# A change to a kernel

A Trainium2 kernel in raw Bass. Each change is traced through the code before it is run; then its result is given, and at the end why.

## The inputs

From the reference program:

~~~python
kernel_name = 'mk_decoder_postln_d4_seqx_r4_d8b339'
~~~

The reference program's inputs, by name, type and shape:

~~~text
x: float32 [2, 1024, 256]
ctx_1024: float32 [2, 77, 256]
mask_BxSxS2_ik1: int32 [2, 1024, 77]
mask_BxSxS2_if1: int32 [2, 1024, 77]
L0_attn_Wq: float32 [256, 256]
L0_attn_bq: float32 [256]
L0_attn_Wdown: float32 [256, 64]
L0_attn_bdown: float32 [64]
L0_attn_Wup: float32 [64, 512]
L0_attn_bup: float32 [512]
L0_attn_Wout: float32 [256, 256]
L0_attn_bout: float32 [256]
L0_xattn_Wq: float32 [256, 256]
L0_xattn_bq: float32 [256]
L0_xattn_Wk: float32 [256, 256]
L0_xattn_bk: float32 [256]
L0_xattn_Wv: float32 [256, 256]
L0_xattn_bv: float32 [256]
L0_xattn_Wo: float32 [256, 256]
L0_xattn_bo: float32 [256]
L0_ffn_w_gate: float32 [1024, 256]
L0_ffn_w_up: float32 [1024, 256]
L0_ffn_w_down: float32 [256, 1024]
L1_attn_wq: float32 [256, 256]
L1_attn_w_down: float32 [256, 128]
L1_attn_wk_up: float32 [128, 256]
L1_attn_wv_up: float32 [128, 256]
L1_attn_wo: float32 [256, 256]
L1_xattn_hW: float32 [256, 256]
L1_xattn_hb: float32 [256]
L1_xattn_cW: float32 [256, 256]
L1_xattn_cb: float32 [256]
L1_xattn_qW: float32 [256, 256]
L1_xattn_qb: float32 [256]
L1_xattn_kW: float32 [256, 256]
L1_xattn_kb: float32 [256]
L1_xattn_vW: float32 [256, 256]
L1_xattn_vb: float32 [256]
L1_xattn_oW: float32 [256, 256]
L1_xattn_ob: float32 [256]
L1_ffn_wr: float32 [256, 8]
L1_ffn_br: float32 [8]
L1_ffn_w1: float32 [8, 256, 1024]
L1_ffn_b1: float32 [8, 1024]
L1_ffn_w2: float32 [8, 1024, 256]
L1_ffn_b2: float32 [8, 256]
L2_attn_Wq: float32 [1024, 256]
L2_attn_Wk: float32 [1024, 256]
L2_attn_Wv: float32 [1024, 256]
L2_attn_Wo: float32 [256, 1024]
L2_attn_Wg: float32 [1024, 256]
L2_attn_Wog: float32 [1024, 256]
L2_attn_Wd: float32 [16, 256]
L2_attn_bd: float32 [16]
L2_attn_norm_w: float32 [1024]
L2_xattn_Wq: float32 [256, 256]
L2_xattn_bq: float32 [256]
L2_ffn_Wr: float32 [256, 8]
L2_ffn_W1: float32 [8, 256, 1024]
L2_ffn_W2: float32 [8, 1024, 256]
L3_attn_Wq: float32 [1024, 256]
L3_attn_Wk: float32 [1024, 256]
L3_attn_Wv: float32 [1024, 256]
L3_attn_Wo: float32 [256, 1024]
L3_attn_bo: float32 [256]
L3_xattn_Wq: float32 [256, 256]
L3_xattn_bq: float32 [256]
L3_xattn_Wk: float32 [256, 256]
L3_xattn_bk: float32 [256]
L3_xattn_Wv: float32 [256, 256]
L3_xattn_bv: float32 [256]
L3_xattn_Wo: float32 [256, 256]
L3_xattn_bo: float32 [256]
L3_ffn_w1: float32 [1024, 256]
L3_ffn_b1: float32 [1024]
L3_ffn_w2: float32 [256, 1024]
L3_ffn_b2: float32 [256]
~~~

## The kernel

This version passes the check below. Parts that the changes do not touch are left out, as marked.

~~~python
from contextlib import ExitStack
import numpy as np
import concourse.bass as bass
from concourse import mybir
F32 = mybir.dt.float32
BF16 = mybir.dt.bfloat16
I32 = mybir.dt.int32
ALU = mybir.AluOpType
ACT = mybir.ActivationFunctionType
X_AXIS = mybir.AxisListType.X
P = 128
B, T, D = 2, 1024, 256
N = B * T
KT = D // P
CW = 512
NCH = N // CW
S2 = 77
H = 16
DH = D // H
G = 4
NG = H // G
TT = T // P
MASKED = -1.0e30
class Mem:
# ... lines 25 to 33 left out
    def sb(self, name, shape, dt=F32):
        return self.ctx.enter_context(self.nc.sbuf_tensor(f"{self.name}_{name}", shape, dt))
    def ps(self, name, shape, dt=F32):
        return self.ctx.enter_context(self.nc.psum_tensor(f"{self.name}_{name}", shape, dt))
    def sem(self, name):
        self.sems.append(self.nc.alloc_semaphore(f"{self.name}_{name}"))
        return self.sems[-1]
def over(ap, n):
    return ap.unsqueeze(1).broadcast_to([ap.shape[0], n, ap.shape[1]])
def along(ap, n):
    return ap.unsqueeze(2).broadcast_to([ap.shape[0], ap.shape[1], n])
class Core:
    def __init__(self, nc, A):
        self.nc, self.A = nc, A
        sb = nc.alloc_sbuf_tensor
        self.xT = sb("xT", [P, KT, N], F32)
        self.yT = sb("yT", [P, KT, N], F32)
        self.ident = sb("ident", [P, P], F32)
# ... lines 52 to 58 stand in the diff
        self.ones_set = nc.alloc_semaphore("core_set")
        self.ln = {n: nc.alloc_semaphore(f"ln_{n}") for n in
                   ("mean_summed", "centred", "squared", "var_summed", "root", "rstd", "normed")}
        self.ln_calls = 0
def load_stage(nc, core):
    A = core.A
    with nc.Block() as block:
        @block.sync
# ... lines 67 to 79 stand in the diff
    core.ln_calls += 1
    yT, xT = core.yT, core.xT
    PAIR = 2
    with Mem(nc, f"ln{core.ln_calls}") as m:
# ... lines 84 to 88 left out
        block = m.ctx.enter_context(nc.Block())
        @block.tensor
        def _(pe):
            with pe.Fori(0, NCH // PAIR) as i:
                for u in range(PAIR):
                    pe.wait_ge(s["centred"], base + i * PAIR)
# ... lines 95 to 98 left out
                for u in range(PAIR):
                    pe.wait_ge(s["squared"], base + i * PAIR + u + 1)
                    pe.wait_ge(s["root"], base + i * PAIR)
# ... lines 102 to 106 left out
        def _(act):
            with act.Fori(0, NCH // PAIR) as i:
# ... lines 109 to 113 left out
                for u in range(PAIR):
                    act.wait_ge(s["var_summed"], base + i * PAIR + u + 1)
                    act.wait_ge(s["rstd"], base + i * PAIR)
                    nc.scalar.activation(root[:, u, :], var[:, u, :], ACT.Sqrt,
                                         bias=core.eps[:]).then_inc(s["root"], 1)
        @block.vector
        def _(dve):
            with dve.Fori(0, NCH // PAIR) as i:
                for u in range(PAIR):
                    cols = bass.ds(i * PAIR * CW + u * CW, CW)
# ... lines 124 to 126 left out
                for u in range(PAIR):
                    cols = bass.ds(i * PAIR * CW + u * CW, CW)
# ... lines 129 to 134 left out
def store_stage(nc, core):
    stored = nc.alloc_semaphore("result_stored")
    with nc.Block() as block:
        @block.sync
        def _(sp):
            sp.dma_start(core.A["out"], core.xT[:]).then_inc(stored, 16)
            sp.wait_ge(stored, 16)
def paged_attention_stage(nc, core):
    A = core.A
    xT, yT = core.xT, core.yT
# ... lines 145 to 150 left out
    STEPS = [(tc, gt) for tc in range(T // CW) for gt in range(TT) if gt * P < (tc + 1) * CW]
# ... lines 152 to 157 left out
    parts_dram = [nc.dram_tensor(f"{name}_{n}_parts", (NP3, NI, G * DH, T), BF16, kind="Internal").ap() for n in "qk"]
    neg_dram = nc.dram_tensor(f"{name}_neg_dram", (NP3, G * T), BF16, kind="Internal").ap()
    den_dram = nc.dram_tensor(f"{name}_den_dram", (G, T), F32, kind="Internal").ap()
    inv_dram = nc.dram_tensor(f"{name}_inv_dram", (G, T), F32, kind="Internal").ap()
    with ExitStack() as both:
        v_all = both.enter_context(nc.sbuf_tensor(f"{name}_v_all", [P, NI, TT, P], F32))
        with Mem(nc, name + "_qkv") as m:
# ... lines 165 to 171 left out
            full = m.sb("full", [P, 2, T])
# ... lines 173 to 175 left out
            Y = [m.ps(f"Y{n}", [P, 2, 2, CW]) for n in range(2)]
            loaded, unit_mm, lat_ready, v_copied = m.sem("loaded"), m.sem("unit_mm"), m.sem("lat_ready"), m.sem("v_copied")
# ... lines 178 to 331 left out
                def load(it, par):
                    for stack, which in ((Q, 0), (K, 1)):
                        for n, part in enumerate(PARTS[which]):
                            src = parts_dram[which][part:part + 1, bass.ds(it, 1), :, :].rearrange("c i (j d) t -> (c i d) j t", d=DH)
                            sp.dma_start(stack[n * DH:(n + 1) * DH, par, :, :], src).then_inc(stack_loaded[par], 16)
# ... lines 337 to 350 left out
                def step(it, half, par, first, last):
                    sp.wait_ge(neg_copied, it + 1)
                    sp.dma_start(neg_dram.rearrange("c (x n) -> (c x) n", n=P), negT[:]).then_inc(neg_out, 16)
                    sp.wait_ge(neg_out, it * 16 + 16)
                    sp.dma_start(Q[KP:KP + NP3, par, :, :].rearrange("p j t -> p (j t)"), neg_dram).then_inc(neg_in, 16)
                    if not first:
                        if not last:
                            sp.wait_ge(scores_mm, it * NE)
                            load(it + 1, 1 - par)
                        invert_denominators(it - 1)
# ... lines 361 to 504 left out
                def step(it, half, par, first, last):
                    if not last:
                        for n, unit in enumerate(UNITS):
                            maximum(it + 1, n, unit)
                            if n == NU // 2 and not first:
                                invert(it - 1)
                        split(it + 1)
                    else:
                        invert(it - 1)
# ... lines 514 to 528 left out
                def step(it, half, par, first, last):
                    if not first:
                        pool.wait_ge(pv_mm, it * NQ)
                    nc.gpsimd.tensor_copy(v[par][:], v_all[:, bass.ds(it, 1), :, :].rearrange("p o t n -> p (o t) n")).then_inc(v_staged, 1)
                    if not first:
                        norm(it - 1)
# ... lines 535 to 537 left out
    A = core.A
    xT, yT = core.xT, core.yT
# ... lines 540 to 563 left out
        mx = m.sb("mx", [P, H])
# ... lines 565 to 575 left out
            m.sem(n) for n in ("loaded", "staged", "q_mm", "lat_ready", "kv_mm", "biased", "turned_c", "turned_s", "rotated",
                               "prod_done", "sc_done", "max_done", "centred", "exp_done", "den_done", "den_inv", "pv_prod",
                               "pv_sum", "o_ready", "oT_mm", "oT_ready", "out_mm", "added")]
        block = m.ctx.enter_context(nc.Block())
        STATIC = [(wq, "wq"), (wdown, "wdown"), (bdown, "bdown"), (wup, "wup"), (wout, "wout"), (bout, "bout"),
                  (bq, "bq"), (bup, "bup"), (cos, "cos"), (sin, "sin")]
        ALL = 16 * len(STATIC)
        @block.sync
        def _(sp):
            for dst, src in STATIC:
                sp.dma_start(dst[:], A[f"L0_attn_{src}"]).then_inc(loaded, 16)
# ... lines 587 to 725 left out
    A = core.A
    xT, yT = core.xT, core.yT
# ... lines 728 to 741 left out
        mx = m.sb("mx", [P, B, SUB])
# ... lines 743 to 751 left out
        t_ps = [m.ps(f"t_ps{u}", [P, CW]) for u in range(B)]
        (loaded, ctx_mm, ctx_ready, kv_mm, k_ready, v_ready, keep_set, fill_set, h_mm, h_ready, q_mm, q_ready, s_mm, kept,
         filled, max_done, centred, exp_done, den_done, den_inv, p_ready, p_turned, pT_ready, o_mm, o_ready, out_mm, added) = [
            m.sem(n) for n in ("loaded", "ctx_mm", "ctx_ready", "kv_mm", "k_ready", "v_ready", "keep_set", "fill_set", "h_mm",
                               "h_ready", "q_mm", "q_ready", "s_mm", "kept", "filled", "max_done", "centred", "exp_done",
                               "den_done", "den_inv", "p_ready", "p_turned", "pT_ready", "o_mm", "o_ready", "out_mm", "added")]
        block = m.ctx.enter_context(nc.Block())
        ALL = 16 * (len(names) + 1 + masked)
        @block.sync
        def _(sp):
            sp.dma_start(ctxT[:], A["ctxT"]).then_inc(loaded, 16)
            for n in names:
                sp.dma_start(wt[n][:], A[f"{name}_{n}"]).then_inc(loaded, 16)
            if masked:
                sp.dma_start(mask_i[:], A[f"{name}_mask"]).then_inc(loaded, 16)
# ... lines 767 to 907 left out
    A = core.A
    xT, yT = core.xT, core.yT
# ... lines 910 to 912 left out
    R = G * NG
# ... lines 914 to 931 left out
        mx = m.sb("mx", [P, R])
# ... lines 933 to 937 left out
        t_ps = m.ps("t_ps", [P, HALF, P])
# ... lines 939 to 944 left out
        block = m.ctx.enter_context(nc.Block())
        STATIC = [(wq, "qw"), (bq, "qb"), (wk, "kw"), (bk, "kb"), (wv, "vw"), (bv, "vb"), (wo, "ow"), (bo, "ob"), (mask_i, "mask")]
        ALL = 16 * (len(STATIC) + 1)
        @block.sync
        def _(sp):
            sp.dma_start(ctxT[:], A["ctxT"]).then_inc(loaded, 16)
            for dst, src in STATIC:
                sp.dma_start(dst[:], A[f"{name}_{src}"]).then_inc(loaded, 16)
# ... lines 953 to 1098 left out
    A = core.A
    xT, yT = core.xT, core.yT
    F = 1024
    FT = F // P
    NT = N // P
# ... lines 1104 to 1129 left out
        g_ps = m.ps("g_ps", [P, F])
        u_ps = m.ps("u_ps", [P, F])
        h_ps = m.ps("h_ps", [P, FT, P], BF16)
# ... lines 1133 to 1138 left out
        block = m.ctx.enter_context(nc.Block())
        W = [(wg, "gw"), (wu, "uw"), (wd, "dw")]
        @block.sync
        def _(sp):
            for n, (_, src) in enumerate(W):
                sp.wait_ge(s["w_mult"], n)
                sp.dma_start(w32[:], A[f"L0_ffn_{src}"]).then_inc(s["w_loaded"], 16)
# ... lines 1146 to 1227 left out
            def step(n, p):
                stage(n + 1)
                sigmoid(n, p)
                quant_x(n + 1)
                quant_h(n)
# ... lines 1233 to 1314 left out
def float_ffn_stage(nc, core):
    A = core.A
    xT, yT = core.xT, core.yT
    F = 1024
    FT = F // P
    NF = FT // 2
# ... lines 1321 to 1323 left out
    with Mem(nc, "L3_ffn") as m:
        w1 = m.sb("w1", [P, KT, F])
        b1 = m.sb("b1", [P, FT])
        w2f = m.sb("w2f", [P, FT * D])
        w2 = m.sb("w2", [P, FT * D], BF16)
        b2 = m.sb("b2", [P, KT])
# ... lines 1330 to 1338 left out
        h_ps = [m.ps(f"h_ps{n}", [P, 2, CW]) for n in range(2)]
        y_ps = m.ps("y_ps", [P, KT, CW])
        names = ("loaded", "w_done", "h_mm", "relu_done", "hq_done", "y_mm", "y_read", "q_step", "added")
        s = {n: m.sem(n) for n in names}
        block = m.ctx.enter_context(nc.Block())
        STATIC = [(w1, "w1"), (b1, "b1"), (w2f, "w2"), (b2, "b2")]
        @block.sync
        def _(sp):
            for dst, src in STATIC:
                sp.dma_start(dst[:], A[f"L3_ffn_{src}"]).then_inc(s["loaded"], 16)
# ... lines 1349 to 1368 left out
        def _(act):
            act.wait_ge(s["loaded"], 16 * len(STATIC))
            with act.Fori(0, NCH) as i:
                for f in range(NF):
                    act.wait_ge(s["h_mm"], i * NF + f + 1)
                    act.wait_ge(s["hq_done"], i * NF + f - 1) if f >= 2 else act.wait_ge(s["hq_done"], i * NF)
                    for r in range(2):
                        last = nc.scalar.activation(h[:, f % 2, r * CW:(r + 1) * CW], h_ps[f % 2][:, r, :], ACT.Relu,
                                                    bias=b1[:, 2 * f + r:2 * f + r + 1])
                    last.then_inc(s["relu_done"], 1)
        @block.vector
        def _(dve):
# ... lines 1381 to 1390 left out
            def chain(start):
                seen = [0]
                def count(ins):
# ... lines 1394 to 1398 left out
            count, seen = chain(0)
# ... lines 1400 to 1402 left out
            W_STEPS = seen[0]
            PER = 5 * NF + 7
            with dve.Fori(0, NCH) as i:
                count, seen = chain(i * PER + W_STEPS)
# ... lines 1407 to 1413 left out
                cols = bass.ds(i * CW, CW)
                dve.wait_ge(s["y_mm"], i + 1)
# ... lines 1416 to 1418 left out
                last = round_to(y[:], ym[:], ov[:], y[:], LO, LO_MIN, LO_MAX, True, count)
                last.then_inc(s["added"], 1)
                dve.wait_ge(s["added"], 2 * i + 1)
                nc.vector.tensor_tensor(yT[:, :, cols], xT[:, :, cols], y[:].rearrange("p (k n) -> p k n", k=KT),
                                        ALU.add).then_inc(s["added"], 1)
                dve.wait_ge(s["added"], 2 * i + 2)
                assert seen[0] == PER, seen[0]
E_ = 8
NT = N // P
def router_scores(nc, pe, core, wr, r_ps, done):
    for n in range(NT):
        for kt in range(KT):
            mm = nc.tensor.matmul(r_ps[:, n * E_:(n + 1) * E_], core.xT[:, kt, n * P:(n + 1) * P], wr[:, kt, :],
                                  start=kt == 0, stop=kt == KT - 1)
    mm.then_inc(done, 1)
def first_greatest(nc, step, src, first, mx, tmp, out):
    step(nc.vector.tensor_reduce(mx, src, X_AXIS, ALU.max))
    step(nc.vector.tensor_tensor(tmp, src, along(mx, E_), ALU.is_equal))
# ... lines 1437 to 1547 stand in the diff
        wr = m.sb("wr", [P, KT, E_])
        br = m.sb("br", [P, E_])
        first = m.sb("first", [P, E_])
        sc = m.sb("sc", [P, NT, E_])
        tmp = m.sb("tmp", [P, NT, E_])
        hot = m.sb("hot", [P, NT, E_])
        mx = m.sb("mx", [P, NT])
# ... lines 1555 to 1560 stand in the diff
        @block.sync
        def _(sp):
# ... lines 1563 to 1579 stand in the diff
            def step(ins):
# ... lines 1581 to 1597 stand in the diff
        sel = m.sb("sel", [E_, P])
        same = m.sb("same", [P, P])
        digits = m.sb("digits", [P, len(SHIFTS)], I32)
        pr = m.sb("pr", [P, NT, E_])
        p2 = m.sb("p2", [P, NT, E_])
        tmp = m.sb("tmp", [P, NT, E_])
        hot1, hot2 = m.sb("hot1", [P, NT, E_]), m.sb("hot2", [P, NT, E_])
        mx = m.sb("mx", [P, NT])
        gT = m.sb("gT", [E_, N])
        g = m.sb("g", [P, N])
        hit = m.sb("hit", [P, N])
        rank = m.sb("rank", [P, N])
        low = m.sb("low", [P, 1], I32)
        cand = m.sb("cand", [P, 1], I32)
        digit = m.sb("digit", [P, 1], I32)
        cnt = m.sb("cnt", [P, 1])
        enough = m.sb("enough", [P, 1])
# ... lines 1615 to 1631 stand in the diff
            router_scores(nc, pe, core, wr, r_ps, r_mm)
            pe.wait_ge(g_ready, 1)
            for n in range(NT):
                mm = nc.tensor.transpose(g_ps[0:E_, n * P:(n + 1) * P], p2[:, n, :], core.ident[:])
            mm.then_inc(g_mm, 1)
            pe.wait_ge(gT_ready, 1)
            for c in range(NCH):
                mm = nc.tensor.matmul(g_ps[:, c * CW:(c + 1) * CW], sel[:], gT[:, c * CW:(c + 1) * CW], start=True, stop=True)
            mm.then_inc(rep_mm, 1)
# ... lines 1641 to 1646 stand in the diff
            nc.scalar.activation(pr[:], pr[:], ACT.Exp).then_inc(exp_done, 1)
        @block.vector
        def _(dve):
            steps = [0]
            def step(ins):
                steps[0] += 1
                ins.then_inc(r_step, 1)
                dve.wait_ge(r_step, steps[0])
            V = nc.vector
            dve.wait_ge(loaded, 16 * len(STATIC))
# ... lines 1657 to 1659 left out
            V.tensor_tensor(pr[:], r3, along(mx[:], E_), ALU.subtract).then_inc(exp_in, 1)
# ... lines 1661 to 1670 left out
            V.memset(low[:], 0).then_inc(g_ready, 1)
            dve.wait_ge(g_ready, 1)
            dve.wait_ge(g_mm, 1)
            V.tensor_copy(gT[:], g_ps[0:E_, :]).then_inc(gT_ready, 1)
            dve.wait_ge(rep_mm, 1)
            step(V.tensor_copy(g[:], g_ps[:]))
            for d, shift in enumerate(SHIFTS):
# ... lines 1678 to 1680 left out
                V.tensor_scalar(enough[:], cnt[:], float(CAP), None, ALU.is_ge).then_inc(counted, 1)
# ... lines 1682 to 1687 left out
            step(V.tensor_reduce(cnt[:], hit[:], X_AXIS, ALU.add))
            step(V.tensor_scalar(cnt[:], cnt[:], -1.0, float(CAP), ALU.mult, ALU.add))
            step(V.tensor_tensor(hit[:], g[:], hit[:], ALU.mult))
            step(V.tensor_scalar(rank[:], g[:], thr, None, ALU.is_equal))
# ... lines 1692 to 1704 stand in the diff
CH = T // P
def decay_stage(nc, core):
    A = core.A
    with Mem(nc, "decay") as m:
        wd = m.sb("wd", [P, KT, HL])
        bd = m.sb("bd", [HL, 1])
        ones = m.sb("ones", [HL, P])
# ... lines 1712 to 1714 left out
        t_ps = m.ps("t_ps", [P, NT * HL])
        loaded, z_mm, step_, abs_done, log_done, summed, stored, t_mm, tok_ready = [m.sem(n) for n in (
            "loaded", "z_mm", "step", "abs_done", "log_done", "summed", "stored", "t_mm", "tok_ready")]
        block = m.ctx.enter_context(nc.Block())
        @block.sync
        def _(sp):
            sp.dma_start(wd[:], A["L2_attn_wd"]).then_inc(loaded, 16)
            sp.dma_start(bd[:], A["L2_attn_bd"]).then_inc(loaded, 16)
            sp.wait_ge(summed, NT)
            sp.dma_start(core.decays, z[:]).then_inc(stored, 16)
            sp.wait_ge(stored, 16)
# ... lines 1726 to 1738 left out
        def _(act):
            act.wait_ge(step_, 2)
            nc.scalar.activation(az[:], z[:], ACT.Abs).then_inc(abs_done, 1)
            act.wait_ge(abs_done, 1)
            nc.scalar.activation(az[:], az[:], ACT.Exp, scale=-1.0).then_inc(abs_done, 1)
            act.wait_ge(abs_done, 2)
            nc.scalar.activation(az[:], az[:], ACT.Ln, bias=core.one[0:HL, :]).then_inc(log_done, 1)
# ... lines 1746 to 1762 left out
def linear_attention_stage(nc, core, name, decay):
    A = core.A
    xT, yT = core.xT, core.yT
    NW = 5 if decay else 3
    with Mem(nc, name) as m:
# ... lines 1768 to 1783 left out
        X = [m.ps(f"X{n}", [P, CH, P]) for n in range(4)]
# ... lines 1785 to 1789 left out
            gate = m.sb("gate", [P, T])
# ... lines 1791 to 1794 left out
            gate = m.sb("gate", [P, T])
# ... lines 1796 to 1802 left out
            count_ = m.sb("count", [P, CH])
        loaded, w_loaded, d_loaded = m.sem("loaded"), m.sem("w_loaded"), m.sem("d_loaded")
        pe_done, act_done, dve_done = m.sem("products"), m.sem("activated"), m.sem("vectored")
        set_, batch_in, batch_out, final, cleared = m.sem("set"), m.sem("batch_in"), m.sem("batch_out"), m.sem("final"), m.sem("cleared")
        block = m.ctx.enter_context(nc.Block())
# ... lines 1808 to 2099 left out
    A = core.A
    xT, yT = core.xT, core.yT
# ... lines 2102 to 2109 left out
        same = m.sb("same", [P, VW])
        tri = m.sb("tri", [P, P])
        ones = m.sb("ones", [P, P])
# ... lines 2113 to 2133 left out
        mm = {n: m.sem(f"{n}_mm") for n, _, _ in JOBS}
        read = {n: m.sem(f"{n}_read") for n, _, _ in JOBS}
        loaded, set_, w_loaded = m.sem("loaded"), m.sem("set"), [m.sem("w0_loaded"), m.sem("w1_loaded")]
        k_copied, q_squared = m.sem("k_copied"), m.sem("q_squared")
        rooted, inverted, q_scaled, stated = m.sem("rooted"), m.sem("inverted"), m.sem("q_scaled"), m.sem("stated")
        scale_mul, rd_ready, v_summed, y_mm, y_added, st_step = m.sem("scale_mul"), m.sem("rd_ready"), m.sem("v_summed"), m.sem("y_mm"), m.sem("y_added"), m.sem("st_step")
        block = m.ctx.enter_context(nc.Block())
# ... lines 2141 to 2159 left out
            def weights(par, hp):
                sp.dma_start(w[par][:].rearrange("p k r n -> p (k r n)"),
                             A[f"{name}_w"][bass.ds(hp, 1), :, :].rearrange("o p n -> p (o n)")).then_inc(w_loaded[par], 16)
# ... lines 2163 to 2365 left out
        def _(pool):
            pool.wait_ge(set_, 1)
            for n in range(2):
                nc.gpsimd.memset(vacc[n][:], 0.0).then_inc(scale_mul, 1)
            pool.wait_ge(scale_mul, 2)
            def turn(n, half, par, b, has_next, has_this, has_last):
                if has_next:
                    o = 1 - par
                    pool.wait_ge(read["v"], n + 2)
                    past(pool, mm["o1"], n)
                    for c in range(1, CH):
                        if c > 1:
                            pool.wait_ge(v_summed, (n + 1) * (CH - 1) + c - 1)
                        nc.gpsimd.tensor_tensor(vacc[o][:, c, :], vacc[o][:, c - 1, :], va[o][:, c - 1, :], ALU.add).then_inc(v_summed, 1)
            turns(pool, turn)
def build(nc, A, first=0, last=11):
    core = Core(nc, A)
# ... lines 2383 to 2402 left out
def _tiles(w):
    k, n = w.shape
    return np.ascontiguousarray(w.reshape(k // P, P, n).transpose(1, 0, 2))
def _cols(v):
    return np.ascontiguousarray(v.reshape(-1, P).T)
# ... lines 2408 to 2443 left out
def more_arrays(i, a):
    f = np.float32
    p_ = np.arange(P)
    F_ = 1024
    def bc(v):
        return np.ascontiguousarray(np.broadcast_to(v[None], (P,) + v.shape))
# ... lines 2450 to 2491 left out
    a["sel16"] = (np.arange(E_)[:, None] == p_ // 16).astype(f)
    a["same16"] = (p_[:, None] // 16 == p_ // 16).astype(f)
    j = p_ % 16
    a["digits"] = np.stack([j << sh for sh in SHIFTS[:-1]] + [np.where(j < 4, j, 0x40000000)], 1).astype(np.int32)
# ... lines 2496 to 2506 stand in the diff
    a["tri_add"] = np.where(p_[:, None] <= p_, 0, MASKED).astype(f)
    a["chunk_count"] = bc((np.arange(CH) * P).astype(f))
    a["L2_attn_wd"], a["L2_attn_bd"] = _tiles(i["L2_attn_Wd"].T), i["L2_attn_bd"][:, None]
    for l, ws in (("L2_attn_", ("Wq", "Wk", "Wv", "Wg", "Wog")), ("L3_attn_", ("Wq", "Wk", "Wv"))):
# ... lines 2511 to 2520 left out
    A = {k[3:]: nc.dram_tensor(k, v.shape, mybir.dt.from_np(v.dtype), kind="ExternalInput").ap() for k, v in arrays.items()}
# ... lines 2522 to 2525 left out
~~~

## The check

Each version is built for the chip and then run in the instruction-level simulator with its race detector on. The run must end, and the outputs must be finite and agree with the reference within bounds. A version can fail by a data race, a semaphore race, a deadlock, NaN or inf, wrong values, a read of memory that it has not written, or a refusal by the build. The simulator fills memory that was never written with NaN and refuses most reads of bytes that still belong to an earlier tile. The race detector takes semaphore waits and drains, with what follows from them, as order. Queue order serves between TensorE's matmuls and transposes, except in the row-tile case below; on another engine it does not order a compute instruction's write after an earlier compute instruction's read, whatever the distance. It also counts as data races, when nothing orders them, two engines on one PSUM bank and 32-partition quadrant, reads included; two matmuls from different row tiles of one tiling mode into one bank and quadrant; and two Pool instructions in which different Q7 cores both read or both write the same 16 partitions, the cores being counted from each operand's start partition. A wait on an engine's compute instruction covers its earlier compute instructions. Most reads of SBUF or PSUM bytes last written under another tensor's name are refused, padding included.

## Change 1, to the kernel above

~~~diff
--- before.py
+++ after.py
@@ -52,7 +52,16 @@
         self.mean_w = sb("mean_w", [P, P], F32)
         self.eps = sb("eps", [P, 1], F32)
         self.one = sb("one", [P, 1], F32)
-        self.gates = nc.dram_tensor("gates", (8, N), F32, kind="Internal").ap()
+        SLOTS = N * 2 * 5 // 4 + P
+        self.xg = nc.dram_tensor("slot_tokens", (SLOTS, D), F32, kind="Internal").ap()
+        self.yg = nc.dram_tensor("slot_outputs", (SLOTS, D), F32, kind="Internal").ap()
+        self.slots = sb("slots", [P, 2, N // P], mybir.dt.uint32)
+        self.slot_gates = sb("slot_gates", [P, 2, N // P], F32)
+        self.tile_rows = sb("tile_rows", [P, N // P + 7], mybir.dt.uint32)
+        self.part = sb("part", [P, 1], F32)
+        self.spare = sb("spare", [P, 1], F32)
+        self.zero = sb("zero", [P, D], F32)
+        self.zeroed = nc.alloc_semaphore("slots_zeroed")
         self.decays = nc.dram_tensor("decays", (H, N), F32, kind="Internal").ap()
         self.decay_tok = sb("decay_tok", [P, N // P, H], F32)
         self.loaded = nc.alloc_semaphore("core_loaded")
@@ -67,13 +76,20 @@
         def _(sp):
             sp.dma_start(core.xT[:], A["xT"]).then_inc(core.loaded, 16)
             sp.dma_start(core.ident[:], A["ident"]).then_inc(core.loaded, 16)
-            sp.wait_ge(core.loaded, 32)
+            sp.dma_start(core.part[:], A["part"]).then_inc(core.loaded, 16)
+            sp.dma_start(core.spare[:], A["spare"]).then_inc(core.loaded, 16)
+            sp.wait_ge(core.loaded, 64)
+            sp.wait_ge(core.ones_set, 4)
+            for dram in (core.xg, core.yg):
+                to = dram.rearrange("(s p) d -> p s d", p=P)
+                sp.dma_start(to, over(core.zero[:], to.shape[1])).then_inc(core.zeroed, 16)
         @block.vector
         def _(dve):
             nc.vector.memset(core.mean_w[:], 1.0 / D).then_inc(core.ones_set, 1)
             nc.vector.memset(core.eps[:], 1e-5).then_inc(core.ones_set, 1)
             nc.vector.memset(core.one[:], 1.0).then_inc(core.ones_set, 1)
-            dve.wait_ge(core.ones_set, 3)
+            nc.vector.memset(core.zero[:], 0.0).then_inc(core.ones_set, 1)
+            dve.wait_ge(core.ones_set, 4)
 def layernorm_stage(nc, core):
     s = core.ln
     base = core.ln_calls * NCH
@@ -1437,111 +1453,191 @@
     step(nc.vector.tensor_tensor(tmp, tmp, over(first, NT), ALU.mult))
     step(nc.vector.tensor_reduce(mx, tmp, X_AXIS, ALU.max))
     step(nc.vector.tensor_tensor(out, tmp, along(mx, E_), ALU.is_equal))
-def experts_stage(nc, core, name, func):
+def sparse_experts_stage(nc, core, name, func, choices, groups, tiles, dynamic):
     A = core.A
     xT, yT = core.xT, core.yT
     F = 1024
     FT = F // P
-    NF = FT // 2
+    S = tiles * P
+    WW = A[f"{name}_w"].shape[-1]
+    SPLIT = [(0, min(S, CW))] + ([(CW, S)] if S > CW else [])
+    RING = 4
     with Mem(nc, name) as m:
-        w1 = [m.sb(f"w1_{u}", [P, KT, F]) for u in range(2)]
-        w2 = [m.sb(f"w2_{u}", [P, FT, D]) for u in range(2)]
-        gate = [m.sb(f"gate{u}", [P, N]) for u in range(2)]
-        b1 = m.sb("b1", [P, E_, FT])
-        b2 = m.sb("b2", [P, E_, KT])
-        bias1 = [m.sb(f"bias1_{u}", [P, FT]) for u in range(2)]
-        bias2 = [m.sb(f"bias2_{u}", [P, KT]) for u in range(2)]
-        h = m.sb("h", [P, NF, 2, CW])
-        t = m.sb("t", [P, KT, CW])
+        w = [m.sb(f"w{u}", [P, WW]) for u in range(2)]
+        w1 = [x[:, 0:KT * F].rearrange("p (k n) -> p k n", k=KT) for x in w]
+        w2 = [x[:, KT * F:KT * F + FT * D].rearrange("p (k n) -> p k n", k=FT) for x in w]
+        b1 = [x[:, KT * F + FT * D:KT * F + FT * D + FT] for x in w]
+        b2 = [x[:, WW - D:WW] for x in w]
+        x_tok = m.sb("x_tok", [P, NT, D])
+        xg = [m.sb(f"xg{u}", [P, tiles, D]) for u in range(2)]
+        xgT = [m.sb(f"xgT{u}", [P, KT, S]) for u in range(2)]
+        h = m.sb("h", [P, FT, S])
+        yg = [m.sb(f"yg{u}", [P, tiles, D]) for u in range(2)]
+        got = m.sb("got", [P, RING, choices, D])
+        mix = m.sb("mix", [P, RING, D])
         h_ps = [m.ps(f"h_ps{n}", [P, 2, CW]) for n in range(2)]
-        y_ps = [m.ps(f"y_ps{n}", [P, KT, CW]) for n in range(2)]
-        names = ("bias_loaded", "w_loaded0", "w_loaded1", "bias1_set", "bias2_set", "h_mm", "act_done", "y_mm", "gated", "added", "copied")
-        s = {n: m.sem(n) for n in names}
-        w_loaded = [s["w_loaded0"], s["w_loaded1"]]
+        y_ps = [m.ps(f"y_ps{n}", [P, D]) for n in range(2)]
+        t_ps = [m.ps(f"t_ps{n}", [P, KT, P]) for n in range(2)]
+        sem = {n: m.sem(n) for n in ("x_turned", "x_copied", "scattered", "xg_turned", "xg_copied", "h_mm", "act_done",
+                                     "y_mm", "y_copied", "gathered0", "gathered1", "gathered2", "gathered3", "mixed", "mix_turned", "added")}
+        gathered = [sem[f"gathered{r}"] for r in range(RING)]
+        w_loaded = [m.sem(f"w{u}_loaded") for u in range(2)]
+        xg_loaded = [m.sem(f"xg{u}_loaded") for u in range(2)]
+        y_stored = [m.sem(f"y{u}_stored") for u in range(2)]
         block = m.ctx.enter_context(nc.Block())
-        STEPS = NCH
+        LOOPED = (groups - 1) // 2
+        def over_groups(eng, step):
+            with eng.Fori(0, LOOPED) as i:
+                for u in range(2):
+                    step(i * 2 + u, i, u, True)
+            for g in range(2 * LOOPED, groups):
+                step(g, g // 2, g % 2, g < groups - 1)
+        def rows(dram, g):
+            return dram[bass.ds(g * S, S), :].rearrange("(s p) d -> p s d", p=P)
         @block.sync
         def _(sp):
-            sp.dma_start(b1[:], A[f"{name}_b1"]).then_inc(s["bias_loaded"], 16)
-            sp.dma_start(b2[:], A[f"{name}_b2"]).then_inc(s["bias_loaded"], 16)
-            for ep in range(E_ // 2):
-                for u in range(2):
-                    e = ep * 2 + u
-                    if ep:
-                        sp.wait_ge(s["added"], (e - 1) * STEPS)
-                    sp.dma_start(w1[u][:], A[f"{name}_w1"][e]).then_inc(w_loaded[u], 16)
-                    sp.dma_start(w2[u][:], A[f"{name}_w2"][e]).then_inc(w_loaded[u], 16)
-                    sp.dma_start(gate[u][:], core.gates[e:e + 1, :].broadcast_to([P, N])).then_inc(w_loaded[u], 16)
+            def load(g):
+                sp.dma_start(xg[g % 2][:], rows(core.xg, g)).then_inc(xg_loaded[g % 2], 16)
+            def weights(g):
+                if not dynamic:
+                    sp.dma_start(w[g % 2][:], A[f"{name}_w"][g * P:(g + 1) * P, :]).then_inc(w_loaded[g % 2], 16)
+            for u in range(2):
+                weights(u)
+            sp.wait_ge(sem["scattered"], 16 * choices * NT)
+            for u in range(2):
+                load(u)
+            for g in range(groups):
+                sp.wait_ge(sem["y_copied"], (g + 1) * tiles)
+                sp.dma_start(rows(core.yg, g), yg[g % 2][:]).then_inc(y_stored[g % 2], 16)
+                if g + 2 < groups:
+                    weights(g + 2)
+                    load(g + 2)
         @block.tensor
         def _(pe):
-            with pe.Fori(0, E_ // 2) as ep:
-                for u in range(2):
-                    with pe.Fori(0, NCH // 2) as ch:
-                        for cc in range(2):
-                            n = ep * (2 * STEPS) + u * STEPS + ch * 2 + cc
-                            def hidden(f):
-                                pe.wait_ge(s["act_done"], n * NF + (f - 1)) if f >= 2 else pe.wait_ge(s["act_done"], n * NF)
-                                for r in range(2):
-                                    for kt in range(KT):
-                                        mm = nc.tensor.matmul(h_ps[f % 2][:, r, :], w1[u][:, kt, (2 * f + r) * P:(2 * f + r + 1) * P],
-                                                              xT[:, kt, bass.ds(ch * (2 * CW) + cc * CW, CW)],
-                                                              start=kt == 0, stop=kt == KT - 1)
-                                mm.then_inc(s["h_mm"], 1)
-                            def out(f):
-                                pe.wait_ge(s["act_done"], n * NF + f + 1)
-                                for mt in range(KT):
-                                    for r in range(2):
-                                        mm = nc.tensor.matmul(y_ps[cc][:, mt, :], w2[u][:, 2 * f + r, mt * P:(mt + 1) * P],
-                                                              h[:, f, r, :], start=f == 0 and r == 0, stop=f == NF - 1 and r == 1)
-                                return mm
-                            pe.wait_ge(w_loaded[u], ep * 48 + 48)
-                            hidden(0)
-                            pe.wait_ge(s["gated"], ep * (4 * STEPS) + u * (2 * STEPS) + ch * 4)
-                            for f in range(1, NF):
-                                hidden(f)
-                                out(f - 1)
-                            out(NF - 1).then_inc(s["y_mm"], 1)
+            for n in range(NT):
+                if n >= 2:
+                    pe.wait_ge(sem["x_copied"], n - 1)
+                for kt in range(KT):
+                    ins = nc.tensor.transpose(t_ps[n % 2][:, kt, :], xT[:, kt, n * P:(n + 1) * P], core.ident[:])
+                ins.then_inc(sem["x_turned"], 1)
+            pe.wait_ge(sem["x_copied"], NT)
+            def turn(g, half, u):
+                pe.wait_ge(xg_loaded[u], half * 16 + 16)
+                for s in range(tiles):
+                    k = g * tiles + s
+                    if not isinstance(k, int) or k >= 2:
+                        pe.wait_ge(sem["xg_copied"], k - 1)
+                    b = (u * tiles + s) % 2
+                    for kt in range(KT):
+                        ins = nc.tensor.transpose(t_ps[b][:, kt, :], xg[u][:, s, kt * P:(kt + 1) * P], core.ident[:])
+                    ins.then_inc(sem["xg_turned"], 1)
+            turn(0, 0, 0)
+            def step(g, half, u, has_next):
+                pe.wait_ge(w_loaded[u], half * 16 + 16)
+                pe.wait_ge(sem["xg_copied"], (g + 1) * tiles)
+                for f in range(FT):
+                    if not isinstance(g, int) or g or f >= 2:
+                        pe.wait_ge(sem["act_done"], g * FT + f - 1) if f >= 2 or isinstance(g, int) else pe.wait_ge(sem["act_done"], g * FT)
+                    for lo, hi in SPLIT:
+                        for kt in range(KT):
+                            ins = nc.tensor.matmul(h_ps[f % 2][:, lo // CW, 0:hi - lo], w1[u][:, kt, f * P:(f + 1) * P], xgT[u][:, kt, lo:hi],
+                                                   start=kt == 0, stop=kt == KT - 1)
+                    ins.then_inc(sem["h_mm"], 1)
+                if has_next:
+                    turn(g + 1, half + u, 1 - u)
+                pe.wait_ge(sem["act_done"], g * FT + FT)
+                for s in range(tiles):
+                    k = g * tiles + s
+                    if not isinstance(k, int) or k >= 2:
+                        pe.wait_ge(sem["y_copied"], g * tiles + s - 1 if s or isinstance(g, int) or u else g * tiles)
+                    for f in range(FT):
+                        ins = nc.tensor.matmul(y_ps[(u * tiles + s) % 2][:], h[:, f, s * P:(s + 1) * P], w2[u][:, f, :],
+                                               start=f == 0, stop=f == FT - 1)
+                    ins.then_inc(sem["y_mm"], 1)
+            over_groups(pe, step)
+            for n in range(NT):
+                pe.wait_ge(sem["mixed"], n * choices + choices)
+                if n >= 2:
+                    pe.wait_ge(sem["added"], n - 1)
+                for kt in range(KT):
+                    ins = nc.tensor.transpose(t_ps[n % 2][:, kt, :], mix[:, n % RING, kt * P:(kt + 1) * P], core.ident[:])
+                ins.then_inc(sem["mix_turned"], 1)
         @block.scalar
         def _(act):
-            act.wait_ge(s["bias_loaded"], 32)
-            with act.Fori(0, E_ // 2) as ep:
-                for u in range(2):
-                    e = ep * 2 + u
-                    nc.scalar.copy(bias1[u][:], b1[:, bass.ds(e, 1), :].rearrange("p o k -> p (o k)")).then_inc(s["bias1_set"], 1)
-                    act.wait_ge(s["bias1_set"], e + 1)
-                    with act.Fori(0, NCH // 2) as ch:
-                        for cc in range(2):
-                            n = ep * (2 * STEPS) + u * STEPS + ch * 2 + cc
-                            act.wait_ge(s["y_mm"], n)
-                            for f in range(NF):
-                                act.wait_ge(s["h_mm"], n * NF + f + 1)
-                                for r in range(2):
-                                    last = nc.scalar.activation(h[:, f, r, :], h_ps[f % 2][:, r, :], func,
-                                                                bias=bias1[u][:, 2 * f + r:2 * f + r + 1])
-                                last.then_inc(s["act_done"], 1)
+            def step(g, half, u, has_next):
+                act.wait_ge(w_loaded[u], half * 16 + 16)
+                for f in range(FT):
+                    act.wait_ge(sem["h_mm"], g * FT + f + 1)
+                    nc.scalar.activation(h[:, f, :], h_ps[f % 2][:].rearrange("p c n -> p (c n)")[:, 0:S], func,
+                                         bias=b1[u][:, f:f + 1]).then_inc(sem["act_done"], 1)
+            over_groups(act, step)
         @block.vector
         def _(dve):
-            nc.vector.tensor_copy(yT[:], xT[:]).then_inc(s["copied"], 1)
-            dve.wait_ge(s["copied"], 1)
-            dve.wait_ge(s["bias_loaded"], 32)
-            with dve.Fori(0, E_ // 2) as ep:
-                for u in range(2):
-                    e = ep * 2 + u
-                    dve.wait_ge(s["gated"], ep * (4 * STEPS) + 2 * STEPS * u)
-                    nc.vector.tensor_copy(bias2[u][:], b2[:, bass.ds(e, 1), :].rearrange("p o k -> p (o k)")).then_inc(s["bias2_set"], 1)
-                    with dve.Fori(0, NCH // 2) as ch:
-                        for cc in range(2):
-                            n = ep * (2 * STEPS) + u * STEPS + ch * 2 + cc
-                            cols = bass.ds(ch * (2 * CW) + cc * CW, CW)
-                            dve.wait_ge(s["bias2_set"], e + 1)
-                            dve.wait_ge(w_loaded[u], ep * 48 + 48)
-                            dve.wait_ge(s["y_mm"], n + 1)
-                            dve.wait_ge(s["added"], n)
-                            for mt in range(KT):
-                                nc.vector.scalar_tensor_tensor(t[:, mt, :], y_ps[cc][:, mt, :], bias2[u][:, mt:mt + 1],
-                                                               gate[u][:, cols], ALU.add, ALU.mult).then_inc(s["gated"], 1)
-                            dve.wait_ge(s["gated"], 2 * n + 2)
-                            nc.vector.tensor_tensor(yT[:, :, cols], yT[:, :, cols], t[:], ALU.add).then_inc(s["added"], 1)
+            for n in range(NT):
+                dve.wait_ge(sem["x_turned"], n + 1)
+                nc.vector.tensor_copy(x_tok[:, n, :], t_ps[n % 2][:].rearrange("p k n -> p (k n)")).then_inc(sem["x_copied"], 1)
+            def turned(g, u):
+                for s in range(tiles):
+                    dve.wait_ge(sem["xg_turned"], g * tiles + s + 1)
+                    nc.vector.tensor_copy(xgT[u][:, :, s * P:(s + 1) * P], t_ps[(u * tiles + s) % 2][:]).then_inc(sem["xg_copied"], 1)
+            turned(0, 0)
+            def step(g, half, u, has_next):
+                if has_next:
+                    turned(g + 1, 1 - u)
+                dve.wait_ge(w_loaded[u], half * 16 + 16)
+                dve.wait_ge(y_stored[u], half * 16)
+                for s in range(tiles):
+                    dve.wait_ge(sem["y_mm"], g * tiles + s + 1)
+                    nc.vector.tensor_tensor(yg[u][:, s, :], y_ps[(u * tiles + s) % 2][:], b2[u], ALU.add).then_inc(sem["y_copied"], 1)
+            over_groups(dve, step)
+            def tile_out(n):
+                dve.wait_ge(sem["mix_turned"], n + 1)
+                nc.vector.tensor_tensor(yT[:, :, n * P:(n + 1) * P], t_ps[n % 2][:], xT[:, :, n * P:(n + 1) * P], ALU.add).then_inc(sem["added"], 1)
+            for n in range(NT):
+                r = n % RING
+                dve.wait_ge(gathered[r], 16 * choices * (n // RING + 1))
+                if n >= RING:
+                    dve.wait_ge(sem["mix_turned"], n - RING + 1)
+                nc.vector.tensor_scalar(mix[:, r, :], got[:, r, 0, :], core.slot_gates[:, 0, n:n + 1], None, ALU.mult).then_inc(sem["mixed"], 1)
+                if choices == 2:
+                    dve.wait_ge(sem["mixed"], 2 * n + 1)
+                    nc.vector.scalar_tensor_tensor(mix[:, r, :], got[:, r, 1, :], core.slot_gates[:, 1, n:n + 1], mix[:, r, :],
+                                                   ALU.mult, ALU.add).then_inc(sem["mixed"], 1)
+                if n:
+                    tile_out(n - 1)
+            tile_out(NT - 1)
+        @block.gpsimd
+        def _(pool):
+            def weights(g):
+                at = bass.IndirectOffsetOnAxis(core.tile_rows[:, g:g + 1], 0)
+                nc.gpsimd.indirect_dma_start(w[g % 2][:], None, A[f"{name}_w"], at).then_inc(w_loaded[g % 2], 16)
+            if dynamic:
+                weights(0)
+                weights(1)
+            for n in range(NT):
+                pool.wait_ge(sem["x_copied"], n + 1)
+                for c in range(choices):
+                    at = bass.IndirectOffsetOnAxis(core.slots[:, c, n:n + 1], 0)
+                    nc.gpsimd.indirect_dma_start(core.xg, at, x_tok[:, n, :], None).then_inc(sem["scattered"], 16)
+            if dynamic:
+                for g in range(2, groups):
+                    pool.wait_ge(sem["y_copied"], (g - 1) * tiles)
+                    weights(g)
+            for u in range(2):
+                pool.wait_ge(y_stored[u], 16 * ((groups + 1 - u) // 2))
+            for n in range(NT):
+                if n >= RING:
+                    pool.wait_ge(sem["mixed"], choices * (n - RING + 1))
+                for c in range(choices):
+                    at = bass.IndirectOffsetOnAxis(core.slots[:, c, n:n + 1], 0)
+                    nc.gpsimd.indirect_dma_start(got[:, n % RING, c, :], None, core.yg, at).then_inc(gathered[n % RING], 16)
+TILES1 = NT + E_ - 1
+CAP = N * 2 * 5 // 4 // E_
+def slots_token_major(nc, pe, core, slots, ps, ready, done):
+    pe.wait_ge(ready, 1)
+    for n in range(NT):
+        mm = nc.tensor.transpose(ps[:, n * E_:(n + 1) * E_], slots[0:E_, n * P:(n + 1) * P], core.ident[0:E_, 0:E_])
+    mm.then_inc(done, 1)
 def top1_router_stage(nc, core):
     A = core.A
     with Mem(nc, "L1_router") as m:
@@ -1555,6 +1651,19 @@
         gT = m.sb("gT", [E_, N])
         r_ps = m.ps("r_ps", [P, NT * E_])
         g_ps = m.ps("g_ps", [E_, N])
+        before = m.sb("before", [E_, 2 * E_])
+        steps_ = m.sb("steps", [E_, NT])
+        count = m.sb("count", [P, TILES1])
+        ones = m.sb("ones", [E_, N])
+        cum = m.sb("cum", [E_, N])
+        full = m.sb("full", [E_, NT])
+        used = m.sb("used", [E_, 1])
+        used_b = m.sb("used_b", [E_, P])
+        base = m.sb("base", [E_, 1])
+        ends = m.sb("ends", [P, E_])
+        past_ = m.sb("past", [P, TILES1, E_ - 1])
+        owner = m.sb("owner", [P, TILES1])
+        tiles_mm, cum_ready = m.sem("tiles_mm"), m.sem("cum_ready")
         loaded, r_mm, r_step, hot_ready, g_mm, g_ready, stored = [m.sem(n) for n in (
             "loaded", "r_mm", "r_step", "hot_ready", "g_mm", "g_ready", "stored")]
         block = m.ctx.enter_context(nc.Block())
@@ -1563,17 +1672,22 @@
             sp.dma_start(wr[:], A["L1_ffn_wr"]).then_inc(loaded, 16)
             sp.dma_start(br[:], A["L1_ffn_br"]).then_inc(loaded, 16)
             sp.dma_start(first[:], A["first"]).then_inc(loaded, 16)
-            sp.wait_ge(g_ready, 1)
-            sp.dma_start(core.gates, gT[:]).then_inc(stored, 16)
-            sp.wait_ge(stored, 16)
+            sp.dma_start(before[:], A["before"]).then_inc(loaded, 16)
+            sp.dma_start(steps_[:], A["tile_steps"]).then_inc(loaded, 16)
+            sp.dma_start(count[:], A["tile_count"]).then_inc(loaded, 16)
+            sp.wait_ge(core.zeroed, 32)
         @block.tensor
         def _(pe):
-            pe.wait_ge(loaded, 48)
+            pe.wait_ge(loaded, 96)
             router_scores(nc, pe, core, wr, r_ps, r_mm)
             pe.wait_ge(hot_ready, 1)
             for n in range(NT):
                 mm = nc.tensor.transpose(g_ps[:, n * P:(n + 1) * P], hot[:, n, :], core.ident[:])
             mm.then_inc(g_mm, 1)
+            pe.wait_ge(stored, 1)
+            nc.tensor.matmul(r_ps[0:E_, 0:1], before[:, 0:E_], used[:], start=True, stop=True)
+            nc.tensor.matmul(r_ps[:, E_:2 * E_], used_b[:], before[:, E_:2 * E_], start=True, stop=True).then_inc(tiles_mm, 1)
+            slots_token_major(nc, pe, core, cum, r_ps, cum_ready, g_ready)
         @block.vector
         def _(dve):
             steps = [0]
@@ -1581,17 +1695,36 @@
                 steps[0] += 1
                 ins.then_inc(r_step, 1)
                 dve.wait_ge(r_step, steps[0])
-            dve.wait_ge(loaded, 48)
+            dve.wait_ge(loaded, 96)
             dve.wait_ge(r_mm, 1)
             step(nc.vector.tensor_tensor(sc[:], r_ps[:].rearrange("p (n e) -> p n e", e=E_), over(br[:], NT), ALU.add))
             first_greatest(nc, step, sc[:], first[:], mx[:], tmp[:], hot[:])
             nc.vector.memset(tmp[:], 0.0).then_inc(hot_ready, 1)
             dve.wait_ge(g_mm, 1)
-            nc.vector.tensor_copy(gT[:], g_ps[:]).then_inc(g_ready, 1)
+            V = nc.vector
+            step(V.tensor_copy(gT[:], g_ps[:]))
+            step(V.memset(ones[:], 1.0))
+            step(V.tensor_tensor_scan(cum[:], ones[:], gT[:], 0.0, ALU.mult, ALU.add))
+            step(V.tensor_tensor(full[:], cum[:, N - 1:N].broadcast_to([E_, NT]), steps_[:], ALU.is_gt))
+            step(V.tensor_reduce(used[:], full[:], X_AXIS, ALU.add))
+            V.tensor_copy(used_b[:], used[:].broadcast_to([E_, P])).then_inc(stored, 1)
+            dve.wait_ge(tiles_mm, 1)
+            step(V.tensor_scalar(base[:], r_ps[0:E_, 0:1], float(P), None, ALU.mult))
+            step(V.tensor_copy(ends[:], r_ps[:, E_:2 * E_]))
+            V.scalar_tensor_tensor(cum[:], cum[:], base[:], gT[:], ALU.add, ALU.mult).then_inc(cum_ready, 1)
+            step(V.tensor_tensor(past_[:], along(count[:], E_ - 1), over(ends[:, 0:E_ - 1], TILES1), ALU.is_ge))
+            step(V.tensor_reduce(owner[:], past_[:], X_AXIS, ALU.add))
+            step(V.tensor_scalar(owner[:], owner[:], float(P), core.part[:], ALU.mult, ALU.add))
+            step(V.tensor_copy(core.tile_rows[:], owner[:]))
+            dve.wait_ge(g_ready, 1)
+            step(V.tensor_copy(tmp[:], r_ps[:].rearrange("p (n e) -> p n e", e=E_)))
+            step(V.memset(core.slot_gates[:, 0, :], 1.0))
+            step(V.tensor_reduce(mx[:], tmp[:], X_AXIS, ALU.max))
+            step(V.tensor_scalar(mx[:], mx[:], -1.0, None, ALU.add))
+            step(V.tensor_copy(core.slots[:, 0, :], mx[:]))
 SHIFTS = [26, 22, 18, 14, 10, 6, 2, 0]
 def top2_router_stage(nc, core):
     A = core.A
-    CAP = N * 2 * 5 // 4 // E_
     with Mem(nc, "L2_router") as m:
         wr = m.sb("wr", [P, KT, E_])
         first = m.sb("first", [P, E_])
@@ -1615,17 +1748,20 @@
         r_ps = m.ps("r_ps", [P, NT * E_])
         c_ps = m.ps("c_ps", [P, CW])
         g_ps = m.ps("g_ps", [P, N])
+        numbered = m.sb("numbered", [P, N])
+        one_each = m.sb("one_each", [P, E_])
+        base = m.sb("base", [P, 1])
+        slot = m.sb("slot", [P, 2, NT])
         loaded, r_mm, r_step, g_ready, g_mm, gT_ready, rep_mm, counted, c_mm, kept, stored, exp_in, exp_done = [m.sem(n) for n in (
             "loaded", "r_mm", "r_step", "g_ready", "g_mm", "gT_ready", "rep_mm", "counted", "c_mm", "kept", "stored", "exp_in", "exp_done")]
         block = m.ctx.enter_context(nc.Block())
-        STATIC = [(wr, "L2_ffn_wr"), (first, "first"), (sel, "sel16"), (same, "same16"), (digits, "digits")]
+        STATIC = [(wr, "L2_ffn_wr"), (first, "first"), (sel, "sel16"), (same, "same16"), (digits, "digits"),
+                  (one_each, "one_each"), (base, "slot_base")]
         @block.sync
         def _(sp):
             for dst, src in STATIC:
                 sp.dma_start(dst[:], A[src]).then_inc(loaded, 16)
-            sp.wait_ge(kept, 1)
-            sp.dma_start(core.gates, g[0:P:16, :]).then_inc(stored, 16)
-            sp.wait_ge(stored, 16)
+            sp.wait_ge(core.zeroed, 32)
         @block.tensor
         def _(pe):
             pe.wait_ge(loaded, 16 * len(STATIC))
@@ -1641,6 +1777,11 @@
             for d in range(len(SHIFTS)):
                 pe.wait_ge(counted, d + 1)
                 nc.tensor.matmul(c_ps[:, 0:1], same[:], enough[:], start=True, stop=True).then_inc(c_mm, 1)
+            pe.wait_ge(kept, 1)
+            for src, dst in ((numbered, r_ps[:]), (g, c_ps[:, 0:NT * E_])):
+                for n in range(NT):
+                    mm = nc.tensor.matmul(dst[:, n * E_:(n + 1) * E_], src[:, n * P:(n + 1) * P], one_each[:], start=True, stop=True)
+            mm.then_inc(stored, 1)
         @block.scalar
         def _(act):
             act.wait_ge(exp_in, 1)
@@ -1692,13 +1833,31 @@
             step(V.tensor_tensor(g[:], g[:], rank[:], ALU.mult))
             step(V.tensor_tensor_scan(rank[:], core.one[:].broadcast_to([P, N]), rank[:], 0.0, ALU.mult, ALU.add))
             step(V.scalar_tensor_tensor(g[:], rank[:], cnt[:], g[:], ALU.is_le, ALU.mult))
-            V.tensor_tensor(g[:], g[:], hit[:], ALU.add).then_inc(kept, 1)
+            step(V.tensor_tensor(g[:], g[:], hit[:], ALU.add))
+            step(V.tensor_scalar(hit[:], g[:], 0.0, None, ALU.is_gt))
+            step(V.tensor_tensor_scan(rank[:], core.one[:].broadcast_to([P, N]), hit[:], 0.0, ALU.mult, ALU.add))
+            V.scalar_tensor_tensor(numbered[:], rank[:], base[:], hit[:], ALU.add, ALU.mult).then_inc(kept, 1)
+            dve.wait_ge(stored, 1)
+            step(V.tensor_copy(pr[:], r_ps[:].rearrange("p (n e) -> p n e", e=E_)))
+            step(V.tensor_copy(p2[:], c_ps[:, 0:NT * E_].rearrange("p (n e) -> p n e", e=E_)))
+            for c in range(2):
+                step(V.tensor_reduce(slot[:, c, :], pr[:], X_AXIS, ALU.max))
+                step(V.tensor_tensor(tmp[:], pr[:], along(slot[:, c, :], E_), ALU.is_equal))
+                step(V.tensor_tensor(hot1[:], p2[:], tmp[:], ALU.mult))
+                step(V.tensor_reduce(core.slot_gates[:, c, :], hot1[:], X_AXIS, ALU.add))
+                if c == 0:
+                    step(V.tensor_tensor(tmp[:], tmp[:], pr[:], ALU.mult))
+                    step(V.tensor_tensor(pr[:], pr[:], tmp[:], ALU.subtract))
+                step(V.tensor_scalar(mx[:], slot[:, c, :], 0.0, None, ALU.is_equal))
+                step(V.tensor_scalar(mx[:], mx[:], core.spare[:], -1.0, ALU.mult, ALU.add))
+                step(V.tensor_tensor(slot[:, c, :], slot[:, c, :], mx[:], ALU.add))
+                step(V.tensor_copy(core.slots[:, c, :], slot[:, c, :]))
 def top1_experts_stage(nc, core):
     top1_router_stage(nc, core)
-    experts_stage(nc, core, "L1_ffn", ACT.Gelu)
+    sparse_experts_stage(nc, core, "L1_ffn", ACT.Gelu, 1, TILES1, 1, True)
 def top2_experts_stage(nc, core):
     top2_router_stage(nc, core)
-    experts_stage(nc, core, "L2_ffn", ACT.Relu)
+    sparse_experts_stage(nc, core, "L2_ffn", ACT.Relu, 2, E_, CAP // P, False)
 HL = 16
 DL = 64
 NP = HL * DL // P
@@ -2496,11 +2655,18 @@
     a["L1_ffn_wr"], a["L1_ffn_br"] = _tiles(i["L1_ffn_wr"]), bc(i["L1_ffn_br"])
     a["L2_ffn_wr"] = _tiles(i["L2_ffn_Wr"])
     for l, w1, w2 in (("L1_ffn_", "w1", "w2"), ("L2_ffn_", "W1", "W2")):
-        a[l + "w1"] = np.stack([_tiles(w) for w in i[l + w1]])
-        a[l + "w2"] = np.stack([_tiles(w) for w in i[l + w2]])
-    a["L1_ffn_b1"] = np.ascontiguousarray(i["L1_ffn_b1"].reshape(E_, F_ // P, P).transpose(2, 0, 1))
-    a["L1_ffn_b2"] = np.ascontiguousarray(i["L1_ffn_b2"].reshape(E_, KT, P).transpose(2, 0, 1))
-    a["L2_ffn_b1"], a["L2_ffn_b2"] = np.zeros_like(a["L1_ffn_b1"]), np.zeros_like(a["L1_ffn_b2"])
+        b1 = i[l + "b1"] if l + "b1" in i else np.zeros((E_, F_), f)
+        b2 = i[l + "b2"] if l + "b2" in i else np.zeros((E_, D), f)
+        a[l + "w"] = np.concatenate([np.concatenate([_tiles(i[l + w1][e]).reshape(P, -1), _tiles(i[l + w2][e]).reshape(P, -1),
+                                                     _cols(b1[e]), bc(b2[e])], 1) for e in range(E_)], 0)
+    a["part"] = p_[:, None].astype(f)
+    a["spare"] = (N * 2 * 5 // 4 + 1 + p_[:, None]).astype(f)
+    e_ = np.arange(E_)
+    a["before"] = np.concatenate([e_[:, None] < e_, e_[:, None] <= e_], 1).astype(f)
+    a["tile_steps"] = np.repeat((np.arange(NT) * P).astype(f)[None], E_, 0)
+    a["tile_count"] = bc(np.arange(TILES1).astype(f))
+    a["one_each"] = (p_[:, None] == 16 * e_).astype(f)
+    a["slot_base"] = (p_[:, None] // 16 * CAP).astype(f)
     a["same64"] = (p_[:, None] // DL == p_ // DL).astype(f)
     a["same64v"] = np.concatenate([a["same64"], (p_[:, None] // DL == np.arange(2)).astype(f)], 1)
     a["tri_mul"] = (p_[:, None] <= p_).astype(f)
~~~

### Trace

1. Hunks in order.
- Core: drops `gates`; adds DRAM `xg`, `yg` (2688 x 256), SBUF `slots`, `slot_gates`, `tile_rows` [128,23], `part`, `spare`, `zero`, semaphore `zeroed`.
- load_stage: `loaded` to 64, `ones_set` to 4, two zero-fill DMAs on `zeroed`.
- `sparse_experts_stage` replaces `experts_stage`: new SBUF tiles, PSUM `h_ps`, `y_ps`, `t_ps`, indirect DMAs on Pool; called with (choices 1, groups 23, tiles 1, dynamic) and (2, 8, 5, static).
- top1 router: new loads (96), scan, two matmuls into `r_ps`, `slots_token_major`, writes `tile_rows`, `slots`, `slot_gates`.
- top2 router: loads 7 x 16, matmuls into `r_ps` and `c_ps`, slot arithmetic.
- Host arrays: packed `w` (2048+2048+8+256 = 4360 columns), `part`, `spare`, `before`, `tile_steps`, `tile_count`, `one_each`, `slot_base`.

2. load_stage. `sp.wait_ge(core.ones_set, 4)` precedes the DMA that reads `zero`; four memsets give 4. 2688 = 21 x 128, so the rearrange divides. Both routers end with `sp.wait_ge(core.zeroed, 32)`, met only when both fills have landed. Closed.

3. Space. PSUM per partition: `h_ps` 2 x 2 banks, `y_ps` 2 x 1 KiB, `t_ps` 2 x 1 KiB. With one bank each that is 8 banks; whether `m.ps` packs two 1 KiB tensors into one bank is not printed. SBUF for L2: `w` 34 KiB, `x_tok` 16, `xg` 10, `xgT` 10, `h` 20, `yg` 10, `got` 8, `mix` 4, about 112 KiB beside about 36 KiB of Core. Far from the limit.

4. top1 router, the bank of `r_ps` (512 bytes). The two PE matmuls wait for `stored` = 1, raised by the copy into `used_b`, after the read of the scores. DVE reads `r_ps[0:E_, 0:1]` and `r_ps[:, E_:2*E_]` after `tiles_mm`, each through `step`. The transposes wait for `cum_ready`, raised later on DVE; the final DVE read waits for `g_ready`. All ordered.

5. `cum` values. `base` = 128 x tiles before the expert; `cum` = (rank + base) x hot; the maximum less 1 is the 0-based slot. `used` counts thresholds 0, 128, ... 1920 below the expert's token count, which is ceil(count/128). `owner` counts `ends[e] <= g` for e < 7, at most 7, so the rows 128 x owner + p stay below 1024, the row count of `L1_ffn_w`. Consistent.

6. Do the top1 groups fit in `xg` and `yg`? `SLOTS = N * 2 * 5 // 4 + P` = 5120 + 128 = 5248. Step 1 and step 2 used 2688, which is wrong: 2048 x 2 x 5 / 4 = 5120. So SLOTS = 5248 = 41 x 128, which divides. Top1 needs 23 x 128 = 2944 rows. Top2: CAP = 640, 8 x 640 = 5120 rows, spare rows (5121 + p) − 1 ≤ 5247. All in bounds.

7. top1 experts, PE `turn`. `t_ps[b]` with b = u. turn(0) follows `x_copied` = 16. Inside the loop (LOOPED = 11, g = 0..21) turn(g+1) has symbolic k = g+1 and waits for `xg_copied` ≥ g; `step` has already waited for g+1. Bank 1−u was last read by turned(g−1), count g. Closed. `xg_loaded[1-u]`: g=0, u=0: half 0 → 16 on index 1; g=1, u=1: half 1 → 32 on index 0, load(2). SP issues load(2) after `y_copied` ≥ 1, group 0, which needs nothing from step 1. No cycle.

8. `h` reuse. ACT writes `h[:, f]` for g+1 after `h_mm` of that group, and those matmuls follow the y-matmuls of g in the PE queue; a wait covers earlier instructions. `h_ps[f%2]`: f ≥ 2 waits for `act_done` ≥ 8g+f−1; f < 2 waits for 8g, or 8g+f−1 in the tail, where the earlier wait for `g*FT+FT` covered the group before. Closed.

9. The `y_copied` wait on PE:
`pe.wait_ge(sem["y_copied"], g * tiles + s - 1 if s or isinstance(g, int) or u else g * tiles)`.
L1, g=0 symbolic, u=0: waits 0. g=1: waits 0; bank 1 is fresh. g=2: waits 2. g=3: waits 2, the read of bank 1 by group 1. g=22: waits 21, group 20. L2, g=0: s=1 waits 0, s=2 waits 1 (bank 0), s=4 waits 3. g=1, s=0: bank 1, waits 4, tile k=3. Matches.

10. Weights overwrite. weights(g) into `w[g%2]` waits for `y_copied` ≥ (g−1) x tiles on Pool, or (g−1) x tiles through SP's `(g + 1) * tiles` for g+2. That DVE add follows `y_mm` of group g−2, which follows `act_done`, so the PE, ACT and DVE readers are done. `xg[g%2]` was read by turn(g−2), earlier on PE than that `y_mm`. `xgT[1-u]` is rewritten after `xg_turned` of g+1, which covers the h-matmuls of g−1.

11. DMA semaphores. One DMA in flight per `w_loaded[u]`, `xg_loaded[u]`: the next is issued only after its waiters passed. `y_stored[u]`: DVE waits half x 16 before writing `yg[u]`; the next store follows that `y_copied`. Pool's totals: groups 23 → 16 x 12 and 16 x 11; groups 8 → 64 and 64. `scattered` and `gathered[r]` are waited at full counts: 16 x choices x (n//4+1), the next round gated by `mixed`.

12. Scatter into `core.xg`. Each indirect DMA names the whole tensor as destination, and Pool puts no wait between the 16 (L1) or 32 (L2) scatters beyond `x_copied`. The Trainium skill page "DMA: Bandwidth & Descriptors" states that DMAs on one queue are not ordered. In L1 the slots are unique, so actual rows are disjoint. In L2 a dropped choice goes to row 5120+p, which depends only on the partition. Can two scatters hit that row? It needs dropped choices at the same p in two (n, c) pairs. An expert's mean load is 512 against CAP 640, so drops need a skewed router; the input values are not printed. With drops of some tens of tokens, a shared p is near certain, and nothing orders the two writes. The values would be harmless: `yg` spare rows stay zero.

13. Stale rows. L1 padding rows hold zeros; L2 unused slots hold L1 tokens written under the same name, finite and never gathered. The L2 scatter follows the L1 loads through block ends.

14. top2 gates. With both choices dropped, `pr` is all 0, `tmp` all 1, the gate is the sum of `p2`, 0. With one kept, c=1 gives `tmp` all 1 and the gate equals the kept gate, multiplied by the zero spare row of `yg`: contribution 0. Correct. `numbered` up to 5120 is exact in fp32. The matmuls into `r_ps` and `c_ps` wait for `kept`, after all DVE reads.

15. Final mix. PE transposes into `t_ps[n%2]` for n < 2 wait for `mixed`, later on DVE than all `turned` copies. `mix[r]` rewrite waits for `mix_turned` n−3. DVE tile_out(n−1) after mix n; PE n waits for `added` n−1, tile_out(n−2), issued earlier. No cycle. The write of `yT` is x + mix, as before.

16. Weighing. No fault is certain on the printed lines. The possible one is step 12: unordered scatters to a shared spare row in L2, present only if tokens are dropped. A capacity-limited router with nonuniform scores makes drops plausible, yet 640 is well above the mean. Bank packing of the 1 KiB PSUM tiles is unprinted. The riskiest access is the scatter into `core.xg`, whose readers are closed by `sp.wait_ge(sem["scattered"], 16 * choices * NT)`. The forecast is a pass, with a data race the main alternative.

Verdict before the run: it passes the check (chance of passing: 57 in 100).

### Result

The version failed with a data race.

~~~text
RaceCondition: Single-core race (core 0)
WRITE(slot_tokens) without proper synchronization with prior op WRITE(slot_tokens) that updates L2_ffn_scattered to 32, but this WRITE only waited on L2_ffn_scattered >= 0 since its last clear or decrement (2268 increments before that are not counted). Both are SDMA packets (numbered per (queue, engine) ring, over the whole run, in the order their producers registered them): prior is packet #56 on SWDGE queue 0 (qPoolDynamic) engine 0; current is packet #58 on SWDGE queue 0 (qPoolDynamic) engine 0: same ring (engine 0), but no packet from #56 up to (not including) #58 carries DMB or WB, and a  [cut]
Prior Instruction I-11084 :  PL DMACopy out=[dt.float32@slot_tokens_set:[[256, 5248], [1, 256]]] in=[dt.float32@L2_ffn_x_tok_set:[[4096, 128], [1, 256]], dt.uint32@slots_set+16:[[32, 128], [1, 1]], R[Pool_last_index_11082]] queue=qPoolDynamic mode=Copy oob_is_err=True cce_op=AluOpType.bypass single_packet=False ant_dge_precooked=False  update:S[L2_ffn_scattered]+=16
Current Instruction I-11091 :  PL DMACopy out=[dt.float32@slot_tokens_set:[[256, 5248], [1, 256]]] in=[dt.float32@L2_ffn_x_tok_set+256:[[4096, 128], [1, 256]], dt.uint32@slots_set+17:[[32, 128], [1, 1]], R[Pool_last_index_11089]] queue=qPoolDynamic mode=Copy oob_is_err=True cce_op=AluOpType.bypass single_packet=False ant_dge_precooked=False  update:S[L2_ffn_scattered]+=16
~~~

## Trying a fix

Step 12 found this fault. `L2_ffn_scattered` at 32 is the scatter of `c` = 1, `n` = 0 (`slots_set+16`). The second write, `slots_set+17`, is `c` = 1, `n` = 1, and waited for 0. A repair must order scatters that can share a spare row, the two choices of one tile included.

~~~diff
--- before.py
+++ after.py
@@ -1619,4 +1619,6 @@
                 for c in range(choices):
                     at = bass.IndirectOffsetOnAxis(core.slots[:, c, n:n + 1], 0)
+                    if choices > 1:
+                        pool.wait_ge(sem["scattered"], 16 * (n * choices + c))
                     nc.gpsimd.indirect_dma_start(core.xg, at, x_tok[:, n, :], None).then_inc(sem["scattered"], 16)
             if dynamic:
~~~

Before scatter number 2n + c, Pool waits for 16 x (2n + c), which is every increment of the earlier scatters, so each write to a spare row lands before the next is issued. The counts run from 0 to 496 and the wait of SP for 512 is unchanged. Each awaited scatter is already issued, so no cycle arises. L1 has unique rows and stays as it was. The remaining risk is a fault in the later L2 groups or in the final values, which this run never reached. Chance of passing: 85 in 100.

The patched version passed the check.

The pass confirms that the added waits close the race and that the output values are in bounds; the patched version was not run on a chip. The patch cures the fault for the check but adds more order than needed: L2 scatters to distinct kept rows lose their overlap too. "A repair must order scatters" is too strong, for distinct spare rows, made in `a["spare"]` and the slot arithmetic with `SLOTS` raised to hold them, would also do.

## Why change 1 failed

The deciding rule comes from the Trainium skill page "DMA: Bandwidth & Descriptors": within one engine and queue a later write is not ordered after an earlier one, and the completion semaphore is what orders them. Before the change the two expert stages and their routers had no scatters: each router stored `core.gates` with one DMA and waited for `stored`.

On a chip the writes of the failing version are truly unordered, but no value suffers. L2 loads only rows below 8 × 640 = 5120 of `xg`, so its spare rows are never read, and the gathers read the spare rows of `yg`, which stay zero.

On a chip. Only the checker objects to this; by the code and the pages no harm to the result on a chip follows (not run).

The trace in hindsight. Step 12 found the fault, then step 16 discounted it: "yet 640 is well above the mean". 640 is only 1.25 × the mean load of 512, and the printed router carries a capacity search (`SHIFTS`, `is_ge` against `float(CAP)`), so dropping is a live path. The spare row also serves any choice whose `numbered` is 0, that is, wherever `hit = g > 0` fails. With 32 scatters sharing 128 rows, two drops on one partition suffice.

Steps 1 and 2 are false where they give 2688 rows; step 6 corrects them to 5248. Step 13 is too broad on the unused L2 slots: L1 writes only rows below 2944 of `xg`, so the rows from there on still hold the zeros of the fill. They are finite and never gathered either way. The failing run ended at the race, so it did not test the output values that step 14 argues for; the pass of the patched version did. It showed no second fault.

To carry over. When several unsynchronised indirect scatters share a destination, compute each fallback or overflow index and check that it differs across DMAs, not only across partitions; where it does not, put a completion wait between them. Treat a data-dependent overflow path under a tight capacity as taken unless the inputs rule it out.
